# A change to a kernel

A Trainium2 kernel in raw Bass. Each change is traced through the code before it is run; then its result is given, and at the end why.

## The inputs

The reference program's inputs, by name, type and shape:

~~~text
L0_attn_x: float32 [8, 256, 256]
L0_attn_qkv_w: float32 [768, 256]
L0_attn_qkv_norm_w: float32 [256]
L0_attn_proj_w: float32 [256, 256]
L0_attn_proj_norm_w: float32 [256]
L0_attn_norm_w: float32 [256]
L0_attn_s: float32 [16]
L0_ffn_gate_w: float32 [256, 64]
L0_ffn_bias: float32 [64]
L0_ffn_w_gate: float32 [64, 256, 96]
L0_ffn_w_up: float32 [64, 256, 96]
L0_ffn_w_down: float32 [64, 96, 256]
L0_ffn_ws_gate: float32 [256, 96]
L0_ffn_ws_up: float32 [256, 96]
L0_ffn_ws_down: float32 [96, 256]
L0_c: float32 [8, 256]
L0_wmod: float32 [256, 1536]
~~~

## The kernel

This version passes the check below. Parts that the changes do not touch are left out, as marked.

~~~python
from contextlib import ExitStack
import concourse.bass as bass
from concourse import mybir
ALU = mybir.AluOpType
ACT = mybir.ActivationFunctionType
F32 = mybir.dt.float32
BF16 = mybir.dt.bfloat16
U32 = mybir.dt.uint32
AX_X = mybir.AxisListType.X
RADD = bass.bass_isa.ReduceOp.add
P = 128
B, N, C = 8, 256, 256
HEADS, HD = 16, 16
T = 128
NT = N // T
KC = C // P
HPJ = HEADS // KC
E, TOPK, F = 64, 6, 96
# ... lines 19 to 27 left out
PAIRS = E // 2
# ... lines 29 to 51 left out
def seen(eng, sem, count):
    if isinstance(count, int) and count <= 0:
        return
    eng.wait_ge(sem, count)
def adaln_attention_moe(nc, x, qkv_w, qkv_norm_w, proj_w, proj_norm_w, norm_w, s, gate_w, bias,
                        w_gate, w_up, w_down, ws_gate, ws_up, ws_down, c, wmod, out):
    with ExitStack() as ctx:
        def sb(name, shape, dt=F32):
            return ctx.enter_context(nc.sbuf_tensor(name, shape, dt))
        def sem(name):
            return ctx.enter_context(nc.semaphore(name))
# ... lines 63 to 65 left out
        ident = sb("ident", [P, P])
# ... lines 67 to 90 left out
        gate_sb = sb("gate_sb", [P, KC, E])
# ... lines 92 to 123 left out
        oT = sb("oT", [P, NT, KC, T])
        osq = sb("osq", [P, NT, KC, T])
# ... lines 126 to 128 left out
        x2 = [sb(f"x2_{i}", [P, NT, C]) for i in range(2)]
        bn2 = sb("bn2", [P, NT, 6])
        mv2 = sb("mv2", [P, NT, 2])
        ve2 = sb("ve2", [P, NT])
        rstd2 = sb("rstd2", [P, NT])
        z2 = sb("z2", [P, NT, C])
        h2row = [sb(f"h2row{i}", [P, NT, KEYS]) for i in range(HBUF)]
        h2T = sb("h2T", [P, KC, N])
        r_exp = sb("r_exp", [P, NT, E])
# ... lines 138 to 160 left out
        picks = sb("picks", [P, 2 * PAIRS])
        pick_u = sb("pick_u", [P, PAIRS], U32)
        pick_t = sb("pick_t", [P, PAIRS], U32)
        pick_j = sb("pick_j", [P, PAIRS], U32)
        tile_f = sb("tile_f", [P, PAIRS])
        j_f = sb("j_f", [P, PAIRS])
        tok_f = sb("tok_f", [P, PAIRS])
# ... lines 168 to 174 left out
        unramp = neg_gap
# ... lines 176 to 198 left out
        abs_rows, sign_rows = sh_g[0:B], z2[0:B]
        y_in = [flat[:, NT * TOPK * C * i:NT * TOPK * C * (i + 1)].rearrange("p (i j c) -> p i j c", i=NT, j=TOPK)
                for i in range(YBUF)]
        ygb = [z1, z2]
        ps_s = ctx.enter_context(nc.psum_tensor("ps_s", [P, 4, 512], F32))
        ps_o = ctx.enter_context(nc.psum_tensor("ps_o", [P, 512], F32))
        ps_a = ctx.enter_context(nc.psum_tensor("ps_a", [P, 512], F32))
        ps_b = ctx.enter_context(nc.psum_tensor("ps_b", [P, 512], F32))
        ps_c = ctx.enter_context(nc.psum_tensor("ps_c", [P, 512], F32))
        e_xt = [ps_a[:, 0:C], ps_b[:, 0:C]]
        e_gups = [ps_s[:, i, 0:2 * F] for i in range(NBUF)]
        e_hts = [ps_s[0:F, NBUF + i, 0:P] for i in range(NBUF)]
# ... lines 211 to 219 stand in the diff
        q_all q_tp q_step q_w p_mean p_step m_exp m_ct m_mm m_cols m_rows0 m_rows ln1_ve ln1_rstd
        z1_ready xt_done
        hT_ready hsq_ready q_done q_taken k_done k_taken v_done
        v_taken kt_done rr_a rr2_ready eps_ready klam_ready qlam_ready kv_done state_ready sc
        mk pv o_taken os_done f5 f_ready proj_done attn_ready x2_ready ln2_ve ln2_rstd
        z2_ready h2_mul h2_ready h2t_done h2T_ready lg_done lg_exp r1 selbf_ready w_step w_ready
        carry_ready gu_done sg_exp sg1 sh_ready dn_done sh_gated pre_ready pos_done slots_ready hot_ready ramp_ready inv_done picks_added
        unramped ix_ready xtp
# ... lines 228 to 230 left out
        S = {n: sem(n) for n in names}
# ... lines 232 to 246 left out
        def before(v, start):
            return isinstance(v, int) and v < start
        def at_end(v, end):
            return isinstance(v, int) and v >= end
        @block.sync
        def _(sp):
# ... lines 253 to 264 left out
            sp.dma_start(gate_sb[:], gate_w.rearrange("(k p) e -> p k e", p=P)).then_inc(S["ld_shared"], 16)
# ... lines 266 to 303 left out
            for n in range(OBUF // 2):
                sp.wait_ge(S[f"st_put{n}"], 32 * ((PAIRS // 2 - 1 - n) // (OBUF // 2) + 1))
# ... lines 306 to 315 left out
        def _(pool):
# ... lines 317 to 335 left out
            hb = head_block[:].rearrange("p (g e) -> p g e", e=HD)
# ... lines 337 to 368 left out
            def norm2_rows(b):
                pool.wait_ge(S["z2_ready"], b + 1)
# ... lines 371 to 373 left out
                g.tensor_tensor(rows, z2[:], spread(mod_b[b % 2][:, 2], 1, NT), ALU.mult).then_inc(S["h2_mul"], 1)
                pool.wait_ge(S["h2_mul"], b + 1)
                g.tensor_tensor(rows, rows, spread(mod_b[b % 2][:, 1], 1, NT), ALU.add).then_inc(S["h2_ready"], 1)
            def unramp_table():
                g.memset(unramp[:], 0.0).then_inc(S["c_const"], 1)
# ... lines 379 to 382 left out
            def step(s):
# ... lines 384 to 389 left out
                g.tensor_tensor(q_lam[:], qT[:, :, T:2 * T], lam_q[:], ALU.mult).then_inc(S["qlam_ready"], 1)
# ... lines 391 to 406 left out
            def get(q):
                seen(pool, S["xtp"], q + 1 - XBUF)
                seen(pool, S["wcol_ready"], q + 1 - XBUF)
                g.indirect_dma_start(out=xr[q % XBUF], out_offset=None, in_=h2_dram,
                                     in_offset=bass.IndirectOffsetOnAxis(ap=tok_ix[:, q:q + 1], axis=0),
                                     bounds_check=last_row, oob_is_err=False).then_inc(S[f"ld_xr{q % XBUF}"], 16)
# ... lines 413 to 426 left out
        def _(act):
            a = nc.scalar
            a.dma_start(qkv_raw, qkv_w.rearrange("(a p) c -> p a c", p=P)).then_inc(S["ld_qkvw"], 16)
            def copy(out_, in_, scale=1.0):
                return a.activation(out_, in_, ACT.Copy, scale=scale)
# ... lines 432 to 443 left out
            a.activation(lam_rev[:], s_row[:], ACT.Exp, scale=neg_left[:, 0:1]).then_inc(S["c_lam"], 1)
            def norm1_out(b):
                act.wait_ge(S["xt_done"], b + 1)
                seen(act, S["inv_done"], b - 3)
                seen(act, S["v_done"], b)
                seen(act, S["kt_done"], b)
                for j in range(KC):
                    last = a.activation(hT[:, j], ps_a[:, N * j:N * j + N], ACT.Identity,
                                        scale=mod_cols[:, 2 + j, b:b + 1], bias=mod_cols[:, j, b:b + 1])
                last.then_inc(S["hT_ready"], 1)
                act.wait_ge(S["hT_ready"], b + 1)
                a.activation(hsq, hT, ACT.Square).then_inc(S["hsq_ready"], 1)
            def gates(b):
                act.wait_ge(S["w_step"], 3 * b + 3)
                act.wait_ge(S["h2_ready"], b + 1)
                for i in range(NT):
                    last = copy(h2row[b % HBUF][:, i, C:KEYS], w_raw[:, i], w_rec[:, i:i + 1])
                last.then_inc(S["w_ready"], 1)
            def ramps(b, upto):
                act.wait_ge(S["slots_ready"], b + 1)
                seen(act, S["v_done"], min(b + 4, B))
                seen(act, S["inv_done"], b)
                for n in range(upto):
                    last = a.activation(ramp[:, n], rise[:], ACT.Relu, bias=place[:, n // TOPK, n % TOPK:n % TOPK + 1])
                act.wait_ge(S["hot_ready"], b + 1)
                a.activation(hot[:, :, 0], hot[:, :, 0], ACT.Copy, scale=row_ix[:, 0:1]).then_inc(S["ramp_ready"], 1)
# ... lines 470 to 476 stand in the diff
                seen(act, S["sg1"], b)
                a.activation(s_exp[:], gate_bank(b)[0:F, 0:N], ACT.Tanh, scale=0.5).then_inc(S["sg_exp"], 1)
            def norm2_out(b):
# ... lines 480 to 486 stand in the diff
                has_prev = not before(s, 1) and not at_end(s, B + 1)
                cur = not at_end(s, B)
                if cur:
                    a.dma_start(fill_v[s], spread(y_zeros[:], 1, N * TOPK // P)).then_inc(S["st_fill"], 16)
                if cur:
                    act.wait_ge(S["q_done"], s + 1)
                    seen(act, S["qlam_ready"], s)
                    copy(qT[:].rearrange("p j t -> p (j t)"), ps_a[:]).then_inc(S["q_taken"], 1)
                    act.wait_ge(S["k_done"], s + 1)
                    for i in range(2):
                        last = copy(k_eo[i][:].rearrange("p j t -> p (j t)"), ps_b[:], even_odd[:, i:i + 1])
# ... lines 498 to 500 left out
                    copy(v_full[:], ps_c[:, 0:C], rr2[:, 0:1])
                    for tile in range(NT):
                        vv = ps_c[:, C * tile:C * tile + C].rearrange("p (a q d) -> p a q d", q=2, d=HD)
                        for i in range(2):
                            last = copy(v_eo[i][:, tile, :, i], vv[:, :, i], rr2[:, tile:tile + 1])
                    last.then_inc(S["v_taken"], 1)
                if s >= 3:
# ... lines 508 to 524 stand in the diff
            act.wait_ge(S["c_misc"], 1)
# ... lines 526 to 532 stand in the diff
            ramps(B - 2, NT * TOPK)
            tanh_shared(B - 1)
            gates(B - 1)
            ramps(B - 1, RAMPS)
            def pair_step(q):
                if not before(q, 0) and not at_end(q, PAIRS):
# ... lines 539 to 541 left out
                if not before(q, 1) and not at_end(q, PAIRS + 1):
                    act.wait_ge(S["htp"], q)
                    copy(e_ht[(q - 1) % NBUF], e_hts[(q - 1) % NBUF]).then_inc(S["ht_taken"], 1)
                if not before(q, 2):
# ... lines 546 to 549 left out
                    copy(e_out[(q - 2) % OBUF], e_dn[n], wcol[(q - 2) % WBUF][:, 0:1]).then_inc(S["e_evac"], 1)
# ... lines 551 to 556 left out
        def _(dve):
# ... lines 558 to 560 left out
            def norm_stats(b, x_, bn, mv, ve, pre_):
# ... lines 562 to 570 left out
                v.tensor_scalar(ve[:], mv[:, :, 1], EPS_LN, None, ALU.add).then_inc(S[pre_ + "_ve"], 1)
            def norm_apply(b, x_, mv, rstd, z, pre_, z_sem):
                dve.wait_ge(S[pre_ + "_rstd"], b + 1)
                for i in range(NT):
                    last = v.tensor_scalar(z[:, i], x_[i], mv[:, i, 0:1], rstd[:, i:i + 1], ALU.subtract, ALU.mult)
                last.then_inc(S[z_sem], 1)
# ... lines 577 to 588 left out
            v.tensor_scalar(c_sig[:], c_sig[:], 1.0, None, ALU.add).then_inc(S["prologue_step"], 1)
            v.tensor_copy(norm_cols[:], cn_t[:, :, B:B + 3]).then_inc(S["prologue_step"], 1)
            dve.wait_ge(S["prologue_step"], 1)
            v.reciprocal(c_sig[:], c_sig[:]).then_inc(S["prologue_step"], 1)
            dve.wait_ge(S["prologue_step"], 3)
# ... lines 594 to 596 left out
            v.tensor_tensor(q_scale[:, 1], norm_cols[:, :, 1], norm_cols[:, :, 2], ALU.mult).then_inc(S["prologue_step"], 1)
            dve.wait_ge(S["q_all"], 1)
            v.tensor_scalar(w_mean[:, 0:1], ps_b[:, 0:1], 1.0 / (3 * C * C), 1e-5, ALU.mult, ALU.max).then_inc(S["q_step"], 1)
            dve.wait_ge(S["q_step"], 1)
            v.reciprocal(w_inv[:, 0:1], w_mean[:, 0:1]).then_inc(S["q_step"], 1)
            dve.wait_ge(S["prologue_step"], 4)
            dve.wait_ge(S["c_const"], 9)
            v.tensor_scalar(stat_w[:, :, 1], q_scale[:, 0], EPS_F, None, ALU.add).then_inc(S["c_misc"], 1)
# ... lines 605 to 623 left out
            v.tensor_scalar(mc[:, 2 * B:4 * B], ps_o[:, 64 + 2 * B:64 + 4 * B], 1.0, None, ALU.add).then_inc(S["m_cols"], 1)
# ... lines 625 to 628 left out
            v.tensor_scalar(part_bit[:], part_ix[:], HD, None, ALU.bitwise_and).then_inc(S["prologue_step"], 1)
            v.tensor_tensor(s_own[:], s_row[:].rearrange("p (j a) -> p j a", j=KC),
                            spread(head_block[:, 0:P:HD], 1, KC), ALU.mult).then_inc(S["c_own"], 1)
            dve.wait_ge(S["prologue_step"], 5)
            v.tensor_scalar(even_odd[:, 1:2], part_bit[:], 1.0 / HD, None, ALU.mult)
            v.tensor_scalar(even_odd[:, 0:1], part_bit[:], -1.0 / HD, 1.0, ALU.mult, ALU.add).then_inc(S["c_misc"], 1)
            dve.wait_ge(S["c_own"], 1)
            v.tensor_reduce(s_part[:], s_own[:], AX_X, ALU.add).then_inc(S["c_own"], 1)
# ... lines 637 to 641 left out
            v.tensor_scalar(w_mean[:, 1:2], ps_c[:, 0:1], 1.0 / (C * C), 1e-5, ALU.mult, ALU.max).then_inc(S["p_mean"], 1)
# ... lines 643 to 649 left out
            def gate_rows():
                dve.wait_ge(S["m_mm"], 3)
                v.tensor_copy(mod_rows[:, 0:2 * C], ps_a[0:B, :])
                v.tensor_copy(mod_rows[:, 2 * C:4 * C], ps_c[0:B, :]).then_inc(S["m_rows0"], 1)
# ... lines 654 to 656 left out
                v.tensor_scalar(sign_rows[:], gates, 0.0, 2.0, ALU.is_ge, ALU.mult).then_inc(S["prologue_step"], 1)
                v.scalar_tensor_tensor(out=abs_rows[:], in0=gates, scalar=-1.0, in1=gates, op0=ALU.mult,
                                       op1=ALU.max).then_inc(S["prologue_step"], 1)
                dve.wait_ge(S["prologue_step"], 6)
                v.tensor_scalar(sign_rows[:], sign_rows[:], 1.0, None, ALU.subtract).then_inc(S["prologue_step"], 1)
                dve.wait_ge(S["prologue_step"], 8)
                v.scalar_tensor_tensor(out=gates, in0=abs_rows[:], scalar=0.25, in1=sign_rows[:], op0=ALU.max,
                                       op1=ALU.mult).then_inc(S["m_rows"], 1)
            def norm2_columns():
                dve.wait_ge(S["m_mm"], 4)
                v.tensor_copy(mc[:, 4 * B:6 * B], ps_b[:, 0:2 * B])
                v.tensor_scalar(mc[:, 6 * B:8 * B], ps_b[:, 2 * B:4 * B], 1.0, None, ALU.add).then_inc(S["m_cols"], 1)
            def rms(b, par):
                dve.wait_ge(S["kt_done"], b + 1)
                v.tensor_scalar(rr_t[:], ps_a[:, C:C + NT], 1.0 / C, EPS_F, ALU.mult, ALU.add).then_inc(S["rr_a"], 1)
                dve.wait_ge(S["rr_a"], b + 1)
                seen(dve, S["v_taken"], b)
                v.reciprocal(rr2[:], rr_t[:]).then_inc(S["rr2_ready"], 1)
                dve.wait_ge(S["kt_done"], b + 1)
                seen(dve, S["kv_done"], b)
                v.tensor_tensor(k_lam[:].rearrange("p (h d) -> p h d", d=HD),
                                ps_a[:, 0:C].rearrange("p (h d) -> p h d", d=HD), spread(lam_rev[:], 2, HD),
                                ALU.mult).then_inc(S["klam_ready"], 1)
                v.tensor_scalar(eps_o[par][:], rr_t[:], HD * EPS_F * EPS_O, None, ALU.mult).then_inc(S["eps_ready"], 1)
            def state_block(b):
                dve.wait_ge(S["kv_done"], b + 1)
                seen(dve, S["pv"], 2 * b)
                v.tensor_tensor(state[:], ps_b[:, 0:KC * P].rearrange("p (j m) -> p j m", j=KC),
                                spread(head_block[:], 1, KC), ALU.mult).then_inc(S["state_ready"], 1)
            def out_norms(b, par):
                dve.wait_ge(S["os_done"], b + 1)
# ... lines 688 to 694 stand in the diff
                dve.wait_ge(S[f"ld_modb{par}"], 16 * (hb + 1))
                for i in range(NT):
# ... lines 697 to 702 stand in the diff
                norm_stats(b, [x2[par][:, i] for i in range(NT)], bn2, mv2, ve2, "ln2")
            def mask(b, tile):
                dve.wait_ge(S["sc"], 2 * b + tile + 1)
                if tile == 0:
                    seen(dve, S["pv"], 2 * b)
                else:
                    dve.wait_ge(S["pv"], 2 * b + 1)
                v.tensor_tensor(scm[:].rearrange("p r j q t -> p (r j q t)"), ps_s[:].rearrange("p r n -> p (r n)"),
                                decay[:].rearrange("p r j q t -> p (r j q t)"), ALU.mult).then_inc(S["mk"], 1)
            def router_scores(b):
                dve.wait_ge(S["lg_exp"], b + 1)
                v.tensor_scalar(r_den[:], r_exp[:], 1.0, None, ALU.add).then_inc(S["r1"], 1)
                dve.wait_ge(S["r1"], b + 1)
                v.reciprocal(r_sig[:], r_den[:]).then_inc(S["route"], 1)
                dve.wait_ge(S["route"], ROUTE_STEPS * b + 1)
                v.tensor_tensor(r_sc[:], r_sig[:], spread(bias_row[:], 1, NT), ALU.add).then_inc(S["route"], 1)
                dve.wait_ge(S["route"], ROUTE_STEPS * b + 2)
                for i in range(NT):
                    for g_ in range(G):
                        last = v.max(g_top[:, i * G + g_], r_sc[:, i, EG * g_:EG * g_ + EG])
                last.then_inc(S["route"], 1)
            def router_choice(b):
                dve.wait_ge(S["route"], ROUTE_STEPS * b + 3)
                v.tensor_tensor(g_sum[:], g_top[:, :, 0].rearrange("p (i g) -> p i g", i=NT),
                                g_top[:, :, 1].rearrange("p (i g) -> p i g", i=NT), ALU.add).then_inc(S["route"], 1)
# ... lines 728 to 763 left out
                v.tensor_tensor(carry[:, 1], carry[:, 0], sel_bf[:, 0], ALU.add).then_inc(S["carry_ready"], 1)
                dve.wait_ge(S["w_step"], 3 * b + 1)
                v.tensor_reduce(w_sum[:], w_raw[:], AX_X, ALU.add).then_inc(S["w_step"], 1)
                dve.wait_ge(S["w_step"], 3 * b + 2)
                v.reciprocal(w_rec[:], w_sum[:]).then_inc(S["w_step"], 1)
            def shared(b):
# ... lines 770 to 774 left out
                v.scalar_tensor_tensor(out=s_h[:], in0=s_gu[:], scalar=0.5, in1=gate_bank(b)[0:F, N:2 * N], op0=ALU.mult,
                                       op1=ALU.mult).then_inc(S["sh_ready"], 1)
            def shared_out(b, par):
                dve.wait_ge(S["dn_done"], b + 1)
                dve.wait_ge(S["ld_gb"], 16)
                seen(dve, S["pre_ready"], b)
                v.tensor_tensor(sh_g[:], shared_bank(b)[:, 0:NT * C].rearrange("p (i c) -> p i c", i=NT), spread(gb_all[:, b], 1, NT),
                                ALU.mult).then_inc(S["sh_gated"], 1)
                dve.wait_ge(S["sh_gated"], b + 1)
                v.tensor_tensor(pre[:, NT * b:NT * b + NT], sh_g[:], x2[par][:], ALU.add).then_inc(S["pre_ready"], 1)
            def slots(b):
# ... lines 786 to 800 left out
                v.tensor_scalar(pair_key[:], tops, -1.0, MAGIC * P, ALU.mult, ALU.add).then_inc(S["slot_step"], 1)
                dve.wait_ge(S["slot_step"], 5 * b + 4)
                seen(dve, S["ramp_ready"], b)
                v.scalar_tensor_tensor(out=place[:], in0=pair_key[:], scalar=MAGIC * P, in1=tops, op0=ALU.subtract,
                                       op1=ALU.add).then_inc(S["slots_ready"], 1)
# ... lines 806 to 810 left out
                v.tensor_tensor(hot[:, :, 1], hot[:, :, 0], spread(pick_key[:, b], 2, PAIRS), ALU.mult
                                ).then_inc(S["hot_ready"], 1)
            def last_ramps():
                for n in range(RAMPS, NT * TOPK):
                    last = v.tensor_scalar(ramp[:, n], rise[:], place[:, n // TOPK, n % TOPK:n % TOPK + 1], 0.0,
                                           ALU.add, ALU.max)
                last.then_inc(S["hot_ready"], 1)
            def add_picks(b):
                dve.wait_ge(S["inv_done"], b + 1)
                seen(dve, S["picks_added"], b)
                if b == 0:
                    v.tensor_copy(picks[:], ps_c[:, P:P + 2 * PAIRS]).then_inc(S["picks_added"], 1)
                else:
# ... lines 824 to 830 stand in the diff
                v.tensor_scalar(pick_j[:], pick_u[:], 7, None, ALU.bitwise_and).then_inc(S["prologue_step"], 1)
# ... lines 832 to 838 stand in the diff
                dve.wait_ge(S["prologue_step"], 14)
# ... lines 840 to 898 stand in the diff
            slots(B - 2)
            router_choice(B - 1)
            add_picks(B - 2)
            slots(B - 1)
            last_ramps()
            add_picks(B - 1)
            indices()
            shared(B - 1)
            for b in range(B - 2, B):
                shared_out(b, b % 2)
            def pair_step(q):
                if not at_end(q, PAIRS - 1):
# ... lines 911 to 914 left out
                if not before(q, 0) and not at_end(q, PAIRS):
                    n = q % NBUF
                    dve.wait_ge(S["ge_exp"], q + 1)
                    v.scalar_tensor_tensor(out=e_gu[n], in0=e_exp[n], scalar=1.0, in1=e_gups[n][:, 0:F],
                                           op0=ALU.add, op1=ALU.mult).then_inc(S["silu_step"], 1)
# ... lines 920 to 931 left out
            def half_sums(b):
                y = y_in[b % YBUF]
                dve.wait_ge(S[f"ld_quad{b % YBUF}"], 96 + 16 * NT * (b // YBUF + 1))
                v.tensor_tensor(y[:, :, 0:3], y[:, :, 0:3], y[:, :, 3:6], ALU.add).then_inc(S["y_half"], 1)
            half_sums(0)
            for b in range(B):
# ... lines 938 to 943 left out
                v.tensor_tensor(pre[:, NT * b:NT * b + NT], ygb[b % 2][:], pre[:, NT * b:NT * b + NT],
                                ALU.add).then_inc(S["y_out"], 1)
        @block.tensor
        def _(pe):
            mm = nc.tensor
# ... lines 949 to 963 left out
            mm.matmul(ps_b[:, 0:1], k_lam[:, 0:P], abs_sum[:, 0:1], start=True, stop=True).then_inc(S["q_all"], 1)
# ... lines 965 to 971 left out
            def gate_rows():
# ... lines 973 to 976 left out
                for i, ps in enumerate((ps_a, ps_c)):
                    for k in range(KC):
                        last = mm.matmul(ps[0:B, :], c_cols[:, k], wmod_sb[:, k, 512 * (i + 1):512 * (i + 2)],
                                        start=(k == 0), stop=(k == KC - 1))
                last.then_inc(S["m_mm"], 1)
            def norm2_columns():
                pe.wait_ge(S["state_ready"], 1)
                for i in range(4):
                    for k in range(KC):
                        last = mm.matmul(ps_b[:, B * i:B * i + B], wmod_sb[:, k, 3 * C + P * i:3 * C + P * i + P], c_cols[:, k],
                                        start=(k == 0), stop=(k == KC - 1))
                last.then_inc(S["m_mm"], 1)
# ... lines 989 to 995 stand in the diff
                    for i in range(NT):
                        last = mm.transpose(ps_a[:, N * j + T * i:N * j + T * i + T], z1[:, i, P * j:P * j + P], ident[:])
                last.then_inc(S["xt_done"], 1)
            norm1_transpose(0)
            pe.wait_ge(S["ld_projw"], 16)
            pe.wait_ge(S["m_cols"], 1)
            for k in range(KC):
                for o in range(2):
                    last = mm.transpose(ps_o[:, C * k + P * o:C * k + P * o + P], proj_raw[:, o, P * k:P * k + P], ident[:])
            last.then_inc(S["q_tp"], 1)
            pe.wait_ge(S["q_w"], 1)
            def project_abs():
                pe.wait_ge(S["q_abs"], 2)
                mm.matmul(ps_c[:, 0:1], k_lam[:, 0:P], abs_sum[:, 1:2], start=True, stop=True).then_inc(S["q_all"], 1)
            def project_qkv(b):
                pe.wait_ge(S["hT_ready"], b + 1)
                for j in range(KC):
                    for k in range(KC):
                        last = mm.matmul(ps_a[:, N * j:N * j + N], w_qkv[:, k, P * j:P * j + P], hT[:, k],
                                        start=(k == 0), stop=(k == KC - 1))
# ... lines 1016 to 1022 stand in the diff
                    pe.wait_ge(S["m_cols"], 2)
                for j in range(KC):
                    for k in range(KC):
                        last = mm.matmul(ps_b[:, N * j:N * j + N], w_qkv[:, k, C + P * j:C + P * j + P], hT[:, k],
                                        start=(k == 0), stop=(k == KC - 1))
                last.then_inc(S["k_done"], 1)
                pe.wait_ge(S["q_taken"], b + 1)
                pe.wait_ge(S["hsq_ready"], b + 1)
                pe.wait_ge(S["c_misc"], 1)
                for i in range(NT):
                    for k in range(KC):
                        last = mm.matmul(ps_a[:, C + i:C + i + 1], hsq[:, k, T * i:T * i + T], stat_w[:, 0, 0:1],
                                        start=(k == 0), stop=(k == KC - 1))
# ... lines 1036 to 1042 stand in the diff
                    pe.wait_ge(S["q_w"], 2)
                for i in range(NT):
                    for k in range(KC):
                        last = mm.matmul(ps_c[:, C * i:C * i + C], hT[:, k, T * i:T * i + T], w_qkv[:, k, 2 * C:3 * C],
                                        start=(k == 0), stop=(k == KC - 1))
                last.then_inc(S["v_done"], 1)
            def first_state(b):
                pe.wait_ge(S["klam_ready"], b + 1)
                pe.wait_ge(S["v_taken"], b + 1)
                pe.wait_ge(S["k_taken"], b + 1)
                for j in range(KC):
                    last = mm.matmul(ps_b[:, P * j:P * j + P], k_lam[:, P * j:P * j + P], v_full[:, P * j:P * j + P],
                                    start=True, stop=True)
                last.then_inc(S["kv_done"], 1)
            def out_stats(b):
                pe.wait_ge(S["o_taken"], b + 1)
                for i in range(NT):
                    for k in range(KC):
                        last = mm.matmul(ps_o[:, i:i + 1], osq[:, i, k], stat_w[:, k, 1:2],
                                        start=(k == 0), stop=(k == KC - 1))
                last.then_inc(S["os_done"], 1)
            def project_out(b):
                pe.wait_ge(S["rr_a"], min(b + 2, B))
                pe.wait_ge(S["klam_ready"], min(b + 2, B))
                for i in range(NT):
                    for k in range(KC):
                        last = mm.matmul(ps_a[:, C * i:C * i + C], oT[:, i, k], w_proj[:, k],
                                        start=(k == 0), stop=(k == KC - 1))
                last.then_inc(S["proj_done"], 1)
            def scores(b, tile):
                if tile == 0:
# ... lines 1074 to 1079 stand in the diff
                for j in range(KC):
                    for q in range(2):
                        col = T * (2 * j + q)
                        for r in range(4):
                            last = mm.matmul(ps_s[:, r, col:col + T], k_eo[q][32 * r:32 * r + 32, j, ts],
                                             qT[32 * r:32 * r + 32, j, ts], start=True, stop=True)
                last.then_inc(S["sc"], 1)
            def values(b, tile):
                if tile == 0:
                    seen(pe, S["p_step"], 3 if b == 0 else 0)
                    seen(pe, S["f5"], b)
                    pe.wait_ge(S["v_taken"], b + 1)
                else:
                    pe.wait_ge(S["state_ready"], b + 1)
                    pe.wait_ge(S["qlam_ready"], b + 1)
                pe.wait_ge(S["mk"], 2 * b + tile + 1)
                for j in range(KC):
                    dst = ps_o[:, 256 * tile + T * j:256 * tile + T * j + T]
                    if tile:
                        mm.matmul(dst, state[:, j], q_lam[:, j], start=True, stop=False, skip_group_check=True)
                    for q in range(2):
                        for r in range(4):
                            vq = v_eo[q][:, tile, 4 * j + r].rearrange("p q d -> p (q d)")
                            last = mm.matmul(dst[32 * r:32 * r + 32], vq, scm[:, r, j, q],
                                             start=(q == 0 and not tile), stop=(q == 1), skip_group_check=True)
                last.then_inc(S["pv"], 1)
            def norm2_transpose(b):
# ... lines 1107 to 1129 stand in the diff
                                        start=(k == 0), stop=(k == KC - 1))
# ... lines 1131 to 1145 stand in the diff
                pe.wait_ge(S["carry_ready"], b + 1)
                for i in range(NT):
                    mm.matmul(ps_c[:, E * i:E * i + E], upper[:], sel_bf[:, i], start=True, stop=False)
                    last = mm.matmul(ps_c[:, E * i:E * i + E], ones_bf[:], carry[:, i], start=False, stop=True)
                last.then_inc(S["pos_done"], 1)
            def invert(b):
                pe.wait_ge(S["v_taken"], min(b + 4, B))
                seen(pe, S["picks_added"], b)
                pe.wait_ge(S["ramp_ready"], b + 1)
                for n in range(NT * TOPK):
                    last = mm.matmul(ps_c[:, P:P + 2 * PAIRS], ramp[:, n], hot[:, n].rearrange("p a q -> p (a q)"),
# ... lines 1157 to 1202 stand in the diff
            invert(B - 3)
            gate_up(B - 1)
            positions(B - 1)
            invert(B - 2)
            pe.wait_ge(S["hot_ready"], B + 1)
# ... lines 1208 to 1215 stand in the diff
            pe.wait_ge(S["slots_ready"], B)
            def pair_step(q):
                if not at_end(q, PAIRS - 1):
                    n = (q + 1) % NBUF
# ... lines 1220 to 1222 left out
                    for k in range(KC):
                        last = mm.transpose(e_xt[n][:, P * k:P * k + P], xr[x][:, k:C:KC], ident[:])
                    last.then_inc(S["xtp"], 1)
                if not before(q, 0) and not at_end(q, PAIRS):
# ... lines 1227 to 1237 left out
                if not before(q, 1) and not at_end(q, PAIRS + 1):
                    n = (q - 1) % NBUF
                    pe.wait_ge(S["gh_ready"], q)
                    mm.transpose(e_hts[n], e_h[n], ident[:]).then_inc(S["htp"], 1)
# ... lines 1242 to 1249 left out
            pe.wait_ge(S["e_evac"], PAIRS)
            pe.wait_ge(S["xt_taken"], PAIRS)
# ... lines 1252 to 1276 left out
~~~

## The check

Each version is built for the chip and then run in the instruction-level simulator with its race detector on. The run must end, and the outputs must be finite and agree with the reference within bounds. A version can fail by a data race, a semaphore race, a deadlock, NaN or inf, wrong values, a read of memory that it has not written, or a refusal by the build. The simulator fills memory that was never written with NaN and refuses most reads of bytes that still belong to an earlier tile.

## Change 1, to the kernel above

~~~diff
--- before.py
+++ after.py
@@ -211,9 +211,9 @@
         ysum = [ps_a, ps_b]
         e_dn = [ps_c[:, 0:C], ps_o[:, 0:C]]
         def shared_bank(b):
-            return ps_s[:, b - (B - 3)] if b >= B - 3 else ps_b
+            return ps_o if b == B - 1 else ps_b
         def gate_bank(b):
-            return {B - 2: ps_o, B - 1: ps_s[:, 3]}.get(b, ps_c)
+            return ps_s[:, 3] if b == B - 1 else ps_s[:, 2]
         names = """
         prologue_step ln1_step ln2_step silu_step slot_step route ld_small ld_c ld_wmod ld_wmod_gates ld_qkvw
         ld_projw ld_shared ld_modb0 ld_modb1 ld_gb st_fill st_mod st_none st_h0 st_h1 st_h2 st_out c_const c_own c_decay0 c_decay c_lam c_misc q_abs
@@ -470,7 +470,7 @@
             def exponentials(b):
                 act.wait_ge(S["lg_done"], b + 1)
                 seen(act, S["r1"], b)
-                a.activation(r_exp[:].rearrange("p i e -> p (i e)"), ps_b[:, 0:NT * E], ACT.Exp,
+                a.activation(r_exp[:].rearrange("p i e -> p (i e)"), ps_s[:, 1, 0:NT * E], ACT.Exp,
                              scale=-1.0).then_inc(S["lg_exp"], 1)
             def tanh_shared(b):
                 act.wait_ge(S["gu_done"], b + 1)
@@ -480,7 +480,7 @@
                 act.wait_ge(S["h2t_done"], b + 1)
                 act.wait_ge(S["m_cols"], 2)
                 for j in range(KC):
-                    last = a.activation(h2T[:, j], ps_a[:, N * j:N * j + N], ACT.Identity,
+                    last = a.activation(h2T[:, j], ps_s[:, 0, N * j:N * j + N], ACT.Identity,
                                         scale=mod_cols[:, 6 + j, b:b + 1], bias=mod_cols[:, 4 + j, b:b + 1])
                 last.then_inc(S["h2T_ready"], 1)
             def step(s, par, h, hp):
@@ -508,17 +508,15 @@
                     ramps(s - 3, NT * TOPK)
                 if s >= 2:
                     gates(s - 2)
-                if has_prev:
+                act.wait_ge(S["pv"], 2 * s + 2)
+                copy(oT[:].rearrange("p i j t -> p (i j t)"), ps_o[:])
+                a.activation(osq[:].rearrange("p i j t -> p (i j t)"), ps_o[:], ACT.Square).then_inc(S["o_taken"], 1)
+                if s >= 1:
                     norm2_out(s - 1)
-                if has_prev:
+                if s < B - 1:
+                    norm1_out(s + 1)
+                if s >= 1:
                     exponentials(s - 1)
-                if cur:
-                    act.wait_ge(S["pv"], 2 * s + 2)
-                    copy(oT[:].rearrange("p i j t -> p (i j t)"), ps_o[:])
-                    a.activation(osq[:].rearrange("p i j t -> p (i j t)"), ps_o[:], ACT.Square).then_inc(S["o_taken"], 1)
-                if not at_end(s, B - 1):
-                    norm1_out(s + 1)
-                if has_prev and s < B - 1:
                     tanh_shared(s - 1)
             act.wait_ge(S["m_cols"], 1)
             norm1_out(0)
@@ -526,7 +524,6 @@
             act.wait_ge(S["c_const"], 10)
             token_steps(step, B - 1)
             ramps(B - 3, NT * TOPK)
-            tanh_shared(B - 2)
             norm2_out(B - 1)
             exponentials(B - 1)
             gates(B - 2)
@@ -688,7 +685,7 @@
                 dve.wait_ge(S["eps_ready"], b + 1)
                 v.scalar_tensor_tensor(out=fin[:], in0=ps_o[:, 0:NT], scalar=1.0 / C, in1=eps_o[par][:],
                                        op0=ALU.mult, op1=ALU.add).then_inc(S["f5"], 1)
-            def residual(b, par, hb):
+            def residual_scaled(b, par, hb):
                 dve.wait_ge(S["f_ready"], b + 1)
                 dve.wait_ge(S["proj_done"], b + 1)
                 seen(dve, S["pre_ready"], b - 1)
@@ -697,6 +694,7 @@
                     last = v.scalar_tensor_tensor(out=x2[par][:, i], in0=ps_a[:, C * i:C * i + C], scalar=fac[:, i:i + 1],
                                                   in1=mod_b[par][:, 0], op0=ALU.mult, op1=ALU.mult)
                 last.then_inc(S["attn_ready"], 1)
+            def residual(b, par):
                 dve.wait_ge(S["attn_ready"], b + 1)
                 v.tensor_tensor(x2[par][:], x2[par][:], x_all[:, NT * b:NT * b + NT], ALU.add).then_inc(S["x2_ready"], 1)
                 dve.wait_ge(S["x2_ready"], b + 1)
@@ -824,7 +822,7 @@
                     v.tensor_tensor(picks[:], picks[:], ps_c[:, P:P + 2 * PAIRS], ALU.add).then_inc(S["picks_added"], 1)
             def indices():
                 dve.wait_ge(S["unramped"], 1)
-                v.tensor_scalar(pick_u[:], ps_b[:, PAIRS:2 * PAIRS], -1.0, float(P), ALU.mult,
+                v.tensor_scalar(pick_u[:], ps_a[:, PAIRS:2 * PAIRS], -1.0, float(P), ALU.mult,
                                 ALU.add).then_inc(S["prologue_step"], 1)
                 dve.wait_ge(S["prologue_step"], 9)
                 v.tensor_scalar(pick_t[:], pick_u[:], 248, None, ALU.bitwise_and).then_inc(S["prologue_step"], 1)
@@ -832,7 +830,7 @@
                 dve.wait_ge(S["prologue_step"], 10)
                 v.tensor_scalar(tile_f[:], pick_t[:], P / 8.0, None, ALU.mult).then_inc(S["prologue_step"], 1)
                 dve.wait_ge(S["prologue_step"], 12)
-                v.tensor_tensor(tok_f[:], ps_b[:, 0:PAIRS], tile_f[:], ALU.add).then_inc(S["prologue_step"], 1)
+                v.tensor_tensor(tok_f[:], ps_a[:, 0:PAIRS], tile_f[:], ALU.add).then_inc(S["prologue_step"], 1)
                 dve.wait_ge(S["prologue_step"], 13)
                 v.tensor_copy(tok_ix[:], tok_f[:]).then_inc(S["ix_ready"], 1)
                 v.tensor_scalar(j_f[:], pick_j[:], 1.0, None, ALU.mult).then_inc(S["prologue_step"], 1)
@@ -840,59 +838,55 @@
                 v.scalar_tensor_tensor(out=y_ix[:], in0=tok_f[:], scalar=float(TOPK), in1=j_f[:], op0=ALU.mult,
                                        op1=ALU.add).then_inc(S["ix_ready"], 1)
             def step(s, par, h, hp):
-                cur, nxt = not at_end(s, B), not at_end(s, B - 1)
-                has_prev = not before(s, 1) and not at_end(s, B + 1)
-                has_two = not before(s, 2)
-                if has_two:
+                if s >= 2:
                     router_scores(s - 2)
-                if s >= 3:
-                    shared_out(s - 3, 1 - par)
-                if nxt:
+                if s < B - 1:
                     norm1_stats(s + 1)
-                if has_two:
+                if s >= 2:
                     shared(s - 2)
-                if has_prev:
+                if s >= 1:
                     out_norms(s - 1, 1 - par)
-                if has_two:
+                if s >= 2:
                     router_choice(s - 2)
-                if cur:
-                    rms(s, par)
-                if cur:
-                    mask(s, 0)
-                if cur:
-                    state_block(s)
-                if before(s, 1):
+                rms(s, par)
+                mask(s, 0)
+                state_block(s)
+                if s == 0:
                     gate_rows()
-                if has_prev:
-                    residual(s - 1, 1 - par, hp)
-                if nxt:
+                if s >= 1:
+                    residual_scaled(s - 1, 1 - par, hp)
+                mask(s, 1)
+                if s == 0:
+                    norm2_columns()
+                if s >= 1:
+                    residual(s - 1, 1 - par)
+                if s < B - 1:
                     norm1_apply(s + 1)
-                if has_prev:
-                    seen(dve, S["h2_mul"], s - 1)
-                    seen(dve, S["h2t_done"], s - 1)
-                    norm_apply(s - 1, [x2[1 - par][:, i] for i in range(NT)], mv2, rstd2, z2, "ln2", "z2_ready")
-                if cur:
-                    mask(s, 1)
-                if before(s, 1):
-                    norm2_columns()
+                if s >= 1:
+                    norm2_apply(s - 1, 1 - par)
                 if s >= 3:
                     add_picks(s - 3)
-                if has_two:
+                if s >= 2:
                     slots(s - 2)
+                    if s < B - 1:
+                        shared_out(s - 2, par)
+            def norm2_apply(b, par):
+                seen(dve, S["h2_mul"], b)
+                seen(dve, S["h2t_done"], b)
+                norm_apply(b, [x2[par][:, i] for i in range(NT)], mv2, rstd2, z2, "ln2", "z2_ready")
             dve.wait_ge(S["c_lam"], 1)
             dve.wait_ge(S["c_decay"], 1)
             dve.wait_ge(S["c_const"], 10)
             dve.wait_ge(S["ld_shared"], 80)
             token_steps(step, B - 1)
             par, hb = (B - 1) % 2, (B - 1) // 2
-            router_scores(B - 2)
             out_norms(B - 1, par)
             shared_out(B - 3, par)
-            residual(B - 1, par, hb)
+            router_scores(B - 2)
+            residual_scaled(B - 1, par, hb)
+            residual(B - 1, par)
             shared(B - 2)
-            seen(dve, S["h2_mul"], B - 1)
-            seen(dve, S["h2t_done"], B - 1)
-            norm_apply(B - 1, [x2[par][:, i] for i in range(NT)], mv2, rstd2, z2, "ln2", "z2_ready")
+            norm2_apply(B - 1, par)
             router_choice(B - 2)
             router_scores(B - 1)
             add_picks(B - 3)
@@ -989,7 +983,7 @@
             def norm1_transpose(b):
                 pe.wait_ge(S["z1_ready"], b + 1)
                 seen(pe, S["m_rows0"], min(b, 1))
-                seen(pe, S["h2T_ready"], b - 1)
+                seen(pe, S["attn_ready"], b - 1)
                 seen(pe, S["rr_a"], b)
                 seen(pe, S["klam_ready"], b)
                 for j in range(KC):
@@ -1016,7 +1010,6 @@
                 last.then_inc(S["q_done"], 1)
                 if b == 0:
                     project_abs()
-                seen(pe, S["lg_exp"], b - 1)
                 seen(pe, S["sh_gated"], b - 2)
                 seen(pe, S["state_ready"], b)
                 if b == 1:
@@ -1036,7 +1029,8 @@
                 for k in range(KC):
                     last = mm.matmul(ps_a[:, 0:C], hT[:, k, 0:T], w_qkv[:, k, C:2 * C], start=(k == 0), stop=(k == KC - 1))
                 last.then_inc(S["kt_done"], 1)
-                seen(pe, S["sh_ready"], b - 1)
+                seen(pe, S["slots_ready"], b - 2)
+                seen(pe, S["picks_added"], b - 3)
                 seen(pe, S["v_taken"], b)
                 if b == 0:
                     pe.wait_ge(S["p_mean"], 1)
@@ -1074,6 +1068,8 @@
                     pe.wait_ge(S["k_taken"], b + 1)
                     pe.wait_ge(S["q_taken"], b + 1)
                     seen(pe, S["mk"], 2 * b)
+                    seen(pe, S["lg_exp"], b - 1)
+                    seen(pe, S["sh_ready"], b - 1)
                 else:
                     pe.wait_ge(S["mk"], 2 * b + 1)
                 ts = slice(T * tile, T * tile + T)
@@ -1107,23 +1103,16 @@
                 pe.wait_ge(S["z2_ready"], b + 1)
                 for j in range(KC):
                     for i in range(NT):
-                        last = mm.transpose(ps_a[:, N * j + T * i:N * j + T * i + T], z2[:, i, P * j:P * j + P], ident[:])
+                        last = mm.transpose(ps_s[:, 0, N * j + T * i:N * j + T * i + T], z2[:, i, P * j:P * j + P], ident[:])
                 last.then_inc(S["h2t_done"], 1)
             def logits(b):
                 pe.wait_ge(S["h2T_ready"], b + 1)
-                seen(pe, S["state_ready"], min(b + 2, B) if isinstance(b, int) else b + 2)
-                seen(pe, S["sh_gated"], min(b - 1, B - 3))
                 for i in range(NT):
                     for k in range(KC):
-                        last = mm.matmul(ps_b[:, E * i:E * i + E], h2T[:, k, T * i:T * i + T], gate_sb[:, k],
+                        last = mm.matmul(ps_s[:, 1, E * i:E * i + E], h2T[:, k, T * i:T * i + T], gate_sb[:, k],
                                         start=(k == 0), stop=(k == KC - 1))
                 last.then_inc(S["lg_done"], 1)
             def gate_up(b):
-                if b < B - 2:
-                    seen(pe, S["slots_ready"], b)
-                    seen(pe, S["picks_added"], b - 2)
-                elif b == B - 2:
-                    pe.wait_ge(S["f5"], B)
                 for g_ in range(2):
                     for k in range(KC):
                         last = mm.matmul(gate_bank(b)[0:F, N * g_:N * g_ + N], ws_gu[:, k, g_], h2T[:, k],
@@ -1131,15 +1120,17 @@
                 last.then_inc(S["gu_done"], 1)
             def shared_down(b):
                 pe.wait_ge(S["sh_ready"], b + 1)
-                if b < B - 3:
-                    pe.wait_ge(S["lg_exp"], b + 2)
+                if b < B - 2:
+                    pe.wait_ge(S["state_ready"], b + 3)
+                else:
+                    pe.wait_ge(S["sh_gated"], B - 2)
+                    pe.wait_ge(S["f5"], B)
                 for i in range(NT):
                     last = mm.matmul(shared_bank(b)[:, C * i:C * i + C], s_h[:, T * i:T * i + T], ws_d[:], start=True, stop=True)
                 last.then_inc(S["dn_done"], 1)
             def positions(b):
                 pe.wait_ge(S["v_taken"], min(b + 3, B))
                 if b >= B - 2:
-                    pe.wait_ge(S["sh_ready"], B - 2)
                     pe.wait_ge(S["slots_ready"], b)
                     pe.wait_ge(S["picks_added"], b - 1)
                 pe.wait_ge(S["selbf_ready"], b + 1)
@@ -1157,46 +1148,36 @@
                                     start=(n == 0), stop=(n == NT * TOPK - 1))
                 last.then_inc(S["inv_done"], 1)
             def step(s, par, h, hp):
-                cur, nxt = not at_end(s, B), not at_end(s, B - 1)
-                has_prev = not before(s, 1) and not at_end(s, B + 1)
-                has_two = not before(s, 2)
-                if has_prev:
-                    out_stats(s - 1)
-                if cur:
-                    project_qkv(s)
-                    scores(s, 0)
-                if before(s, 1):
+                project_qkv(s)
+                scores(s, 0)
+                if s == 0:
                     gate_rows()
                     pe.wait_ge(S["q_w"], 3)
                     pe.wait_ge(S["ld_shared"], 80)
-                if has_prev:
+                if s >= 1:
                     project_out(s - 1)
-                if cur:
-                    first_state(s)
-                    values(s, 0)
-                    scores(s, 1)
-                if has_two:
+                first_state(s)
+                values(s, 0)
+                scores(s, 1)
+                if s >= 2:
                     positions(s - 2)
                 if s >= 3:
                     invert(s - 3)
-                if before(s, 1):
+                if s >= 2:
+                    shared_down(s - 2)
+                values(s, 1)
+                if s == 0:
                     norm2_columns()
-                if has_prev:
+                if s < B - 1:
+                    norm1_transpose(s + 1)
+                if s >= 1:
                     norm2_transpose(s - 1)
-                if has_prev:
+                out_stats(s)
+                if s >= 1:
                     logits(s - 1)
-                if cur:
-                    values(s, 1)
-                if has_two:
-                    shared_down(s - 2)
-                if nxt:
-                    norm1_transpose(s + 1)
-                if has_prev and s < B - 1:
                     gate_up(s - 1)
             token_steps(step, B - 1)
-            out_stats(B - 1)
             project_out(B - 1)
-            gate_up(B - 2)
             norm2_transpose(B - 1)
             logits(B - 1)
             positions(B - 2)
@@ -1208,8 +1189,8 @@
             invert(B - 1)
             pe.wait_ge(S["picks_added"], B)
             pe.wait_ge(S["c_const"], 14)
-            pe.wait_ge(S["lg_exp"], B)
-            mm.matmul(ps_b[:, 0:2 * PAIRS], unramp[:], picks[:], start=True, stop=True).then_inc(S["unramped"], 1)
+            pe.wait_ge(S["attn_ready"], B)
+            mm.matmul(ps_a[:, 0:2 * PAIRS], unramp[:], picks[:], start=True, stop=True).then_inc(S["unramped"], 1)
             for b in range(B - 2, B):
                 shared_down(b)
             pe.wait_ge(S["pre_ready"], B)
~~~

### Trace

1. Hunks in diff order.
- `shared_bank`: ps_o for b=7, else ps_b. `gate_bank`: ps_s bank 3 for b=7, else bank 2.
- `exponentials` reads ps_s bank 1; `norm2_out` reads ps_s bank 0.
- ACT step: oT/osq copies come first, then norm2_out(s-1), norm1_out(s+1), exponentials(s-1), tanh_shared(s-1). The tail loses tanh_shared(B-2).
- `residual` splits into `residual_scaled` (ps_a → x2, attn_ready) and `residual`. `indices` reads ps_a.
- DVE step and tail are reordered: mask(s,1) precedes residual, and shared_out(s-2) sits at the step's end.
- PE: norm1_transpose waits on attn_ready instead of h2T_ready. The ps_b wait on lg_exp goes, and the ps_c wait on sh_ready becomes slots_ready/picks_added. scores tile 0 gains lg_exp and sh_ready.
- norm2_transpose writes bank 0 and logits bank 1. gate_up drops its waits, shared_down gets new ones, and positions drops sh_ready.
- PE step and tail are reordered, with out_stats(s) in its own step. Unramp goes to ps_a after attn_ready.

2. ps_s, now shared with scores. In step s, PE passes `pe.wait_ge(S["mk"], 2 * b + tile + 1)` in values(s,1), so mk ≥ 2s+2 and mask(s,1) has read all four banks. Only then do norm2_transpose, logits and gate_up write banks 0, 1 and 2. The next whole-bank write is scores(s+1,0). At b=2 it waits lg_exp ≥ 1 and sh_ready ≥ 1, which are exponentials(0) and shared(0). At b=7 both are 6, meaning batch 5. lg_exp implies norm2_out is finished, because logits waited h2T_ready; sh_ready implies tanh finished, if shared waits sg_exp (its first lines are left out and unchanged). Banks 0, 1 and 2 are all covered.

3. Does logits(7) in the tail overwrite bank 1 before exponentials(6) has read it? No scores call lies between. norm2_transpose(7) waits z2_ready 8; DVE reaches norm2_apply(7) only after router_scores(6), whose `dve.wait_ge(S["lg_exp"], b + 1)` requires 7. That orders the read. gate_up(7) uses bank 3, whose last reader was mask(7,1).

4. ps_a. In step s it carries q, then stat and k, then project_out(s-1), then norm1_transpose(s+1). The last waits attn_ready ≥ s, the increment of residual_scaled(s-1): at b=1 it is 0 with nothing to wait for; at b=2 it is 1; at b=7 it is 6. rr_a and klam cover the k reads.

5. At s=7 there is no norm1_transpose, so what keeps project_out(7) from overwriting ps_a while residual_scaled(6) reads it? PE first passes norm2_transpose(6), which needs z2_ready 7. DVE produces that after `residual`, whose first line is `dve.wait_ge(S["attn_ready"], b + 1)` with 7. The read is over. Unramp then waits attn_ready 8, so project_out(7) is consumed too. The later e_xt[0] write needs gathered rows, hence tok_ix, computed from the ps_a reads.

6. ps_b holds k, kv state, then shared_down(s-2). shared_down waits state_ready b+3 = s+1: at s=2 it is 3, at s=7 it is 8, so state_block(s) has read. The next k projection waits sh_gated ≥ (s+1)-2 = s-1, which is shared_out(s-2). For b=7 that is 5, shared_out(4), placed in DVE step 6. In the tail, shared_down(6) waits sh_gated 6, shared_out(5). norm2_columns at s=0 is followed by the m_cols 2 wait at b=1. Logits no longer touches ps_b, so its removed waits have nothing left to guard.

7. ps_o. out_stats(s) waits o_taken s+1 before writing columns that ACT was reading; values(s+1,0) waits f5 s+1. osq is rewritten only after pv 2s+2, which PE raises behind out_stats(s-1); oT's reader project_out(s-1) also precedes it. MATMULs complete in order, as the Trainium skill states for TensorE. stat_w column 1 is behind c_misc 1, already waited in project_qkv(0). shared_down(7) writes ps_o after f5 8.

8. ps_c loses the gates. v(b) now waits slots_ready b-2 and picks_added b-3: at b=3 slots_ready is 1, at b=7 they are 5 and 4, so positions(b-3) and invert(b-4) have been consumed. Could invert(s-3) write the bank while slots(s-2) reads positions? DVE runs add_picks(s-3) before slots(s-2), and it waits inv_done s-2. The same pairing holds in the tail: add_picks(5) before slots(6), add_picks(6) before slots(7).

9. SBUF reuse. residual_scaled(s-1) rewrites the buffer of batch s-3 and waits pre_ready s-2; shared_out(s-3) ran in step s-1. In the tail shared_out(5) precedes residual_scaled(7), which needs pre_ready 6. `shared_out(s - 2, par)` has the parity of s, and norm2_apply receives 1-par for s-1: both correct. z2 keeps h2_mul and h2t_done. h2T is rewritten only after a transpose that PE issued behind the previous gate_up.

10. Deadlock, middle trip s=3. DVE: router_scores(1) needs lg_exp 2, ACT step 2. shared(1) needs tanh(1), ACT step 2. out_norms(2) needs os_done 3, PE step 2. Then rms(3), mask(3,0) and state_block. PE scores(3,0) needs only shared(1), which precedes those. project_out(2) needs rms. mask(3,1) needs scores(3,1), which is ahead of positions(1). PE invert(0) needs ACT ramps(0), which needs slots(0) from step 2 and v_done 4. PE values(3,1) releases ACT's pv 8; norm2_out(2) needs norm2_transpose(2), on PE ahead of out_stats(3). out_stats needs o_taken, first in that ACT group. No cycle. Step 0: DVE norm2_columns follows mask(0,1), and PE issues its matmuls after values(0,1), consistently.

11. Tail. ACT reaches norm2_out(7) after ramps(5), which needs slots(5) from step 7. PE positions(6) needs slots_ready 6 and picks_added 5, from step 7. invert(5), gate_up(7), positions(7) and invert(6) follow the DVE order. shared(6) needs tanh(6), now in ACT step 7. DVE indices needs unramped, issued before shared_down(6). No cycle. The removed lg_exp 8 wait is implied for bank 1 through positions(7): selbf_ready 8 follows router_scores(7).

12. Pool's step is left out and unchanged. The printed producers it can depend on keep their order on DVE apart from mask(s,1) moving earlier, and mask(s,1) waits only on sc and pv of tile 0. No printed line shows a cycle through Pool.

13. Operands: the bank slices are at most 512 fp32, and VectorE takes only one PSUM tensor per instruction in the changed lines. norm2_apply is defined before token_steps runs. The riskiest access is project_out(7) over ps_a, closed by z2_ready 7 behind residual's attn_ready wait. No fault was found, and the change is expected to pass.

Verdict before the run: it passes the check (chance of passing: 86 in 100).

### Result

The version passed the check. It also gave the right result on a Trainium2 chip.

## Why change 1 passed

A near version deadlocked:

~~~text
DeadlockException: Deadlock detected!
simulate(): machine quiescent with 30 timeline(s) still parked — deadlock:
  Core 0: DVE waits for an instruction of its own.
  Core 0: DVE is stuck at I-2308 (EventSemaphore, just before kernel.py:694): pre_ready (Sem192) is 5 and must be >= 6. DVE I-2479 (TensorTensor, kernel.py:782) would add 1, but comes 114 instructions after this wait, on the same engine; 2 more instructions would add to it.
~~~

From that version to this one:

~~~diff
--- before.py
+++ after.py
@@ -882,4 +882,5 @@
             par, hb = (B - 1) % 2, (B - 1) // 2
             out_norms(B - 1, par)
+            shared_out(B - 3, par)
             router_scores(B - 2)
             residual_scaled(B - 1, par, hb)
@@ -895,5 +896,4 @@
             slots(B - 1)
             last_ramps()
-            shared_out(B - 3, par)
             add_picks(B - 1)
             indices()
~~~

The change splits the old residual and reorders DVE's step and tail. The fragile point is a DVE wait fed by DVE itself. Before its first write `residual_scaled` runs `seen(dve, S["pre_ready"], b - 1)`, its third wait after f_ready and proj_done, because it overwrites the x2 buffer that shared_out(b-2) still reads. With b=7 the wait needs 6.

In the steps, `if s < B - 1: shared_out(s - 2, par)` runs for s=2 to 6, batches 0 to 4, so pre_ready is 5 after the loop. The sixth increment comes only from `shared_out(B - 3, par)`, which this version places between `out_norms(B-1, par)` and `residual_scaled(B - 1, par, hb)`.

The near version moves that call behind `last_ramps()`. DVE I-2308 then parks with "pre_ready (Sem192) is 5 and must be >= 6", and I-2479, which would add 1, comes 114 instructions later on the same engine. The 2 more that would add are shared_out(6) and shared_out(7). The rule comes from the code and the message, with the Trainium skill's strict FIFO for VectorE: an engine cannot pass a wait whose needed increment it issues only afterwards. The kernel before the change also called `shared_out(B - 3, par)` ahead of residual(B-1).

The call itself can finish: its dn_done 6 comes from shared_down(5) in PE step 7.

The trace in hindsight. The forecast was right. Step 9 decided it: "In the tail shared_out(5) precedes residual_scaled(7), which needs pre_ready 6." The near run confirms that count of 6, and 5 without the call. Step 11, the tail deadlock check, does not repeat this self-wait.

Step 10 is false in "PE scores(3,0) needs only shared(1)": the printed waits are k_taken 4, q_taken 4, mk 6, lg_exp 2 and sh_ready 2. Its no-cycle finding stands, since those come from work ahead of it.

Step 2 (sg_exp inside shared), step 11 (selbf_ready after router_scores(7)) and step 12 (Pool's step) rested on left-out lines; the pass leaves no failure there in the simulator. Step 12 is also incomplete in naming only mask(s,1) as moved on DVE: shared_out(s-2) now runs ahead of the next step's router_scores, and norm2_columns ahead of norm1_apply(1).

To carry over. When a software-pipelined tail is reordered, count each semaphore that an engine both raises and waits on at the loop's exit, and check that the missing increment is issued before the wait on that engine's queue.
